# A change to a kernel

A Trainium2 kernel in raw Bass. Each change is traced through the code before it is run; then its result is given, and at the end why.

## The inputs

From the reference program:

~~~python
kernel_name = 'mk_conv_seq_d2_conv_nchw256_r2_78722a'
~~~

The reference program's inputs, by name, type and shape:

~~~text
x: float32 [16, 128, 32, 32]
L0_conv_ln1_g: float32 [128]
L0_conv_ln1_b: float32 [128]
L0_conv_qkv_w: float32 [384, 128]
L0_conv_qkv_b: float32 [384]
L0_conv_proj_w: float32 [128, 128]
L0_conv_proj_b: float32 [128]
L0_conv_rpb_table: float32 [225, 8]
L0_conv_ln2_g: float32 [128]
L0_conv_ln2_b: float32 [128]
L0_conv_w1: float32 [512, 128]
L0_conv_b1: float32 [512]
L0_conv_w2: float32 [128, 512]
L0_conv_b2: float32 [128]
L0_conv_rpi: int32 [64, 64]
L1_conv_in_w: float32 [128, 128, 1, 1]
L1_conv_in_b: float32 [128]
L1_conv_out_w: float32 [128, 128, 1, 1]
L1_conv_out_b: float32 [128]
L1_conv_dilh_w: float32 [128, 1, 1, 7]
L1_conv_dilv_w: float32 [128, 1, 7, 1]
L1_conv_pyr_w: float32 [4, 32, 4, 3, 3]
L1_conv_pyr_b: float32 [4, 32]
L1_conv_fuse_w: float32 [128, 1, 1, 1]
L1_conv_fuse_b: float32 [128]
L1_conv_dw11_w: float32 [128, 1, 1, 1]
L1_conv_dw11_b: float32 [128]
L1_conv_cr_w: float32 [3, 128, 1, 3, 3]
L1_conv_cr_b: float32 [3, 128]
L1_conv_batt_w1: float32 [16, 128, 1, 1]
L1_conv_batt_b1: float32 [16]
L1_conv_batt_w2: float32 [5, 16, 1, 1]
L1_conv_batt_b2: float32 [5]
L1_conv_conv_w: float32 [128, 128, 1, 1]
L1_conv_conv_b: float32 [128]
L1_conv_fac_w: float32 [128, 128, 1, 1]
L1_conv_fac_b: float32 [128]
L1_conv_fgm_w1: float32 [128, 128, 1, 1]
L1_conv_fgm_b1: float32 [128]
L1_conv_fgm_w2: float32 [128, 128, 1, 1]
L1_conv_fgm_b2: float32 [128]
L1_conv_fgm_alpha: float32 [128, 1, 1]
L1_conv_fgm_beta: float32 [128, 1, 1]
L1_conv_fgm_boost: float32 [128, 1, 1]
L1_conv_vis_w: float32 [1, 128, 3, 3]
L1_conv_vis_b: float32 [1]
L1_conv_base_weights: float32 [5]
~~~

## The kernel

This version passes the check below. Parts that the changes do not touch are left out, as marked.

~~~python
from contextlib import ExitStack
import numpy as np
import concourse.bass as bass
from concourse import mybir
F32 = mybir.dt.float32
I32 = mybir.dt.int32
ALU = mybir.AluOpType
ACT = mybir.ActivationFunctionType
AX = mybir.AxisListType
IMAGES, C, SIDE = 16, 128, 32
TOK = SIDE * SIDE
P = 128
CH = TOK // P
HALF = TOK // 2
WS, HEADS = 8, 8
WT = WS * WS
HD = C // HEADS
WIN = TOK // WT
PAIRS = WIN // 2
HP = HEADS // 2
VW = 2 * HD + 2
# ... lines 22 to 27 left out
GIVEN = {0: (22, 3), 1: (28, 2)}
# ... lines 29 to 102 left out
def swin_conv_kernel(nc, x, cols, rows, mats, cons, rel_index, out):
    with ExitStack() as ctx:
        def sb(name, *free, dt=F32):
            return ctx.enter_context(nc.sbuf_tensor(name, [P, *free], dt))
        def sem(name):
            return ctx.enter_context(nc.semaphore(name))
        cons_sb, cols_sb, mats_sb = sb("cons_sb", NCONS), sb("cols_sb", NCOLS), sb("mats_sb", NMATS)
        rows_sb = sb("rows_sb", NROWS)
        def con(name):
            at, width = CONS[name]
            return cons_sb[:, at:at + width]
        def col(name, k=0):
            return cols_sb[:, COLS[name][0] + k:COLS[name][0] + k + 1]
# ... lines 116 to 134 left out
        boost = sb("boost", CH, C)
        base = sb("base", ROUTES)
        half_vis_b = sb("half_vis_b", 1)
# ... lines 138 to 144 stand in the diff
        resT = sb("resT", CH, C)
# ... lines 146 to 152 stand in the diff
        score = sb("score", 3, HEADS, WT)
        probT = sb("probT", 2, HP, P)
        stats1, mv1, std1, rstd1 = sb("stats1", CH, 6), sb("mv1", CH, 2), sb("std1", CH), sb("rstd1", CH)
        shift1, shift2 = sb("shift1", CH), sb("shift2", CH)
        nT1 = sb("nT1", CH, C)
        stats2, mv2, std2, rstd2 = sb("stats2", CH, 6), sb("mv2", CH, 2), sb("std2", CH), sb("rstd2", CH)
        row_max = sb("row_max", 3, HEADS)
        inverse = sb("inverse", 2, HEADS)
        attn_tok = sb("attn_tok", 2, C)
        xm = sb("xm", TOK)
        act = sb("act", SIDE, SIDE)
        hor, ver, pyr = sb("hor", S1, S1), sb("ver", S1, S1), sb("pyr", S1, S1)
        hv, py = sb("hv", SIDE, SIDE), sb("py", SIDE, SIDE)
# ... lines 166 to 170 left out
        fa, fb, fc, fd, xe, xo = (fft[:, k] for k in range(6))
# ... lines 172 to 192 left out
        bank = [ctx.enter_context(nc.psum_tensor(f"bank{i}", [P, HALF], F32)) for i in range(8)]
# ... lines 194 to 208 left out
        rel_rows_sb = sem("rel_rows_sb")
        setup_dve = sem("setup_dve")
# ... lines 211 to 217 stand in the diff
        ln1_std = sem("ln1_std")
        ln1_inv = sem("ln1_inv")
        nT_sb = sem("nT_sb")
        res_sb = sem("res_sb")
        nT_ps = sem("nT_ps")
        nC_sb = sem("nC_sb")
# ... lines 224 to 228 left out
        v_ps = sem("v_ps")
        v_sb = sem("v_sb")
        s_ps = sem("s_ps")
        s_biased = sem("s_biased")
# ... lines 233 to 239 left out
        oT_sb = sem("oT_sb")
# ... lines 241 to 251 left out
        xm_sb = sem("xm_sb")
# ... lines 253 to 278 left out
        pyr_sb = sem("pyr_sb")
        pyr_stacked = sem("pyr_stacked")
        pyc_ps = sem("pyc_ps")
        py_sb = sem("py_sb")
        xe_sb = sem("xe_sb")
# ... lines 284 to 289 stand in the diff
        t_sb = sem("t_sb")
        r1_ps = sem("r1_ps")
        r1_sb = sem("r1_sb")
        w_ps = sem("w_ps")
        w_sb = sem("w_sb")
        r2_ps = sem("r2_ps")
        ge_sb = sem("ge_sb")
        go_sb = sem("go_sb")
# ... lines 298 to 301 left out
        ae_ps = sem("ae_ps")
        ae_sb = sem("ae_sb")
        ao_ps = sem("ao_ps")
        ao_sb = sem("ao_sb")
        te_ps = sem("te_ps")
        te_sb = sem("te_sb")
        to_ps = sem("to_ps")
        to_sb = sem("to_sb")
        be_ps = sem("be_ps")
        be_sb = sem("be_sb")
        bo_ps = sem("bo_ps")
# ... lines 313 to 324 left out
        def natural_windows(ap, a):
            return ap.rearrange("p (a r b s) -> p a b r s", a=4, r=WS, b=4)[:, a]
        def windows(ap, a):
            return ap[:, 256 * a:256 * a + 256].rearrange("p (b r s) -> p b r s", b=4, r=WS)
# ... lines 329 to 335 left out
        def _(sp):
            sp.dma_start(mats_sb[:], mats).then_inc(loaded, 16)
            sp.dma_start(cols_sb[:], cols).then_inc(loaded, 16)
            sp.dma_start(cons_sb[:], cons).then_inc(loaded, 16)
            sp.dma_start(rows_sb[:], rows.broadcast_to([P, NROWS])).then_inc(loaded, 16)
            sp.dma_start(x_in[:], x[0]).then_inc(x_loaded, 16)
            index = k_heads_flat[:, 0:WT * WT].bitcast(I32)
            low, high = slice(0, WT * WT // 2), slice(WT * WT // 2, WT * WT)
# ... lines 344 to 350 stand in the diff
            def spread_edge(n):
                sp.wait_ge(z_copied, n + 1)
                for k in range(2):
                    sp.dma_start(z_half(k), z_sb[32 * k:32 * k + 9].rearrange("p h w -> p (h w)"))\
                      .then_inc(z_out, 16)
                sp.wait_ge(z_out, 32 * n + 32)
                for y in range(3):
                    taps = bass.AP(z_dram, y * (3 * GRID1 + S1), [[S1, SIDE], [GRID1 + 1, 3], [1, SIDE]])
                    sp.dma_start(z_rows[0:SIDE, 3 * y:3 * y + 3], taps).then_inc(z_in, 16)
            def widen_edge(n):
                sp.wait_ge(edge_tanhed, n + 1)
                sp.dma_start(edge_dram[:], edge_rows[0:SIDE]).then_inc(edge_out, 16)
                sp.wait_ge(edge_out, 16 * n + 16)
                sp.dma_start(edge.rearrange("p h w -> p (h w)"), bass.AP(edge_dram, 0, [[0, P], [1, TOK]]))\
                  .then_inc(edge_sb, 16)
            def stack_pyramid(n):
                sp.wait_ge(pyr_sb, 2 * n + 2)
                sp.wait_ge(given_sb, 2 * n + 2)
# ... lines 369 to 371 left out
                for s in range(3):
                    part = slice(32 * s, 32 * s + 32)
                    for j in range(4):
                        own = flat[32 * j:32 * j + 32]
                        if j not in GIVEN:
                            sp.dma_start(pyr_stack[part, j, 0:end], own[:, s:s + end]).then_inc(pyr_stacked, 16)
                            continue
                        first, tile = GIVEN[j]
                        low = (1 + first) * S1
                        sp.dma_start(pyr_stack[part, j, 0:low - s], own[:, s:low]).then_inc(pyr_stacked, 16)
                        sp.dma_start(pyr_stack[part, j, low - s:end], given[32 * tile:32 * tile + 32, 0:end - low + s])\
                          .then_inc(pyr_stacked, 16)
            def store(n):
                sp.wait_ge(out_sb, 2 * n + 2)
                sp.dma_start(out[n], y_out[:]).then_inc(stored, 16)
            def spread_keys(i):
                sp.wait_ge(k_sb, 2 * i + 2)
                for h in range(HEADS):
                    part = slice(HD * h, HD * h + HD)
                    sp.dma_start(k_heads[part, h].rearrange("p w k -> p (w k)"), kC[part, :]).then_inc(kh_dma, 16)
            sp.wait_ge(z_zeroed, 1)
            for at in (0, 33 * S1):
                sp.dma_start(bass.AP(z_dram, at, [[GRID1, 9], [1, S1]]), z_sb[0:9, 0]).then_inc(z_rim, 16)
            sp.wait_ge(z_rim, 32)
            load(1)
            sp.wait_ge(zeroed, 1)
# ... lines 398 to 418 left out
            sp.wait_ge(stored, 16 * IMAGES)
        @block.tensor
        def _(pe):
            def turn4(dst, src, k):
                for c in range(4):
                    at = (4 * k + c) * P
                    last = pe.transpose(dst[:, c * P:(c + 1) * P], src[:, at:at + P], ident)
                return last
            def multiply4(dst, src, k, weights, first=None):
                for c in range(4):
                    at = (4 * k + c) * P
# ... lines 430 to 439 stand in the diff
            def key_products(i, k, b):
                pe.wait_ge(nC_sb, 2 * i + k + 1)
                pe.matmul(bank[b][:], w_qkv[:, C:2 * C], nC1[:, HALF * k:HALF * k + HALF],
                          start=True, stop=True).then_inc(k_ps, 1)
            def query_products(i, k, b):
                pe.wait_ge(nC_sb, 2 * i + k + 1)
                pe.matmul(bank[b][:], w_qkv[:, 0:C], nC1[:, HALF * k:HALF * k + HALF],
                          start=True, stop=True).then_inc(q_ps, 1)
            def v(i, k, b):
                wv = w_qkv[:, 2 * C:3 * C].rearrange("p (g e d) -> p e g d", g=HP, e=2)
                for w in range(8):
                    t = nC1[:, (8 * k + w) * WT:(8 * k + w + 1) * WT]
# ... lines 452 to 455 left out
            def scores(i, j):
# ... lines 457 to 459 left out
                else:
                    pe.wait_ge(s_biased, 8 * i + j)
                for e in range(2):
                    w = 2 * j + e
# ... lines 464 to 473 stand in the diff
                    last = pe.transpose(bank[0][:, g * P:(g + 1) * P],
                                        score[:, j % 3, 2 * g:2 * g + 2].rearrange("p h k -> p (h k)"), ident)
                last.then_inc(pT_ps, 1)
            def values(i, j):
                pe.wait_ge(pT_sb, 8 * i + j + 1)
                if j >= 2:
                    pe.wait_ge(oT_sb, 8 * i + j - 1)
                ps = bank[(1, 3)[j % 2]]
                for g in range(HP):
                    for e in range(2):
                        last = pe.matmul(ps[64 * e:64 * e + 64, VW * g:VW * g + VW],
                                         probT[:, j % 2, g, e * WT:(e + 1) * WT],
                                         v_pair[:, 2 * j + e, g].rearrange("p e d -> p (e d)"), start=True, stop=True)
                last.then_inc(o_ps, 1)
# ... lines 488 to 498 stand in the diff
                multiply4(bank[2 - 2 * k], attn_out, k, w_proj).then_inc(proj_ps, 1)
            def n2_transposes(i, k):
# ... lines 501 to 503 left out
                turn4(bank[1 - k], nT_flat, k).then_inc(n2T_ps, 1)
            def up(i, t):
# ... lines 506 to 509 left out
                elif t == 1:
                    pe.wait_ge(oT_sb, 8 * i + 8)
                elif t == 2:
# ... lines 513 to 561 left out
            def in_conv(n, fronts):
                for k in range(2):
                    pe.wait_ge(xm_sb, 2 * n + k + 1)
# ... lines 565 to 567 left out
            def gap_products(n):
                pe.wait_ge(gap_sb, n + 1)
                pe.wait_ge(v_sb, 2 * n + 2)
# ... lines 571 to 578 left out
            def edge_products(n):
                pe.wait_ge(act_sb, 2 * n + 2)
                pe.wait_ge(v_sb, 2 * n + 2)
# ... lines 582 to 597 left out
            def pyramid_pieces():
# ... lines 599 to 603 left out
                while any(chains):
                    tile = min((g for g in range(4) if chains[g]), key=lambda g: busy[g])
                    d, first, end, t = chains[tile].pop(0)
# ... lines 607 to 616 left out
            def pyramid(n, part):
                pe.wait_ge(act_sb, 2 * n + 2)
                pe.wait_ge(xm_sb, 2 * n + 2)
                begin, until = (PYR_TIME * PYR_PARTS[part + k] for k in range(2))
                for at, tile, d, first, t, y0, y1, x0, x1, low, final in PYR_PIECES:
# ... lines 622 to 624 left out
                    to = bank[4 if first == 0 else 5 if tile == d else 3].rearrange("p (h w) -> p h w", w=SIDE)
                    to = to[32 * tile:32 * tile + 32, y0 - first:y1 - first, x0:x1]
# ... lines 627 to 630 left out
                    elif final:
                        last.then_inc(pyr_high_ps, 1)
            def x2_conv(n):
                for k in range(2):
                    pe.wait_ge(z_copied, n + 1)
                    pe.wait_ge(out_sb, 2 * n)
# ... lines 637 to 646 stand in the diff
                    turn4(bank[6 + k], fb, k).then_inc(t_ps, 1)
            def part_products(dst, parts, k):
                for c in range(4):
                    for q in range(4):
                        a, r = divmod(4 * (4 * k + c) + q, 2)
                        at = SIDE * (r if a == 0 else a + 1)
                        last = pe.matmul(dst[32 * q:32 * q + 32, c * P:(c + 1) * P], parts[:, at:at + SIDE],
                                         w1_scaled[:], start=True, stop=True)
                return last
            def r_even(n):
                for k in range(2):
                    pe.wait_ge(xe_sb, n + 1)
                    pe.wait_ge(xs_sb, 2 * n + 2)
                    pe.wait_ge(h_sb, 2 * n + k + 1)
                    part_products(bank[4 + k], xe, k).then_inc(r1_ps, 1)
            def dft_columns(n):
                for k in range(2):
                    pe.wait_ge(t_sb, 2 * n + k + 1)
                    if k == 0:
                        pe.matmul(bank[6][:, 0:P], con("dft_w0"), fa[:, 0:P], start=True, stop=True)
                        last = pe.matmul(bank[6][:, P:4 * P], con("dft_w"), fa[:, P:4 * P], start=True, stop=True)
                    else:
                        last = pe.matmul(bank[7][:], con("dft_w"), fa[:, 4 * P:8 * P], start=True, stop=True)
                    last.then_inc(w_ps, 1)
            def r_odd(n):
                for k in range(2):
                    pe.wait_ge(xo_sb, n + 1)
# ... lines 674 to 687 stand in the diff
                    turn4(bank[6 + k], fa, k).then_inc(te_ps, 1)
            def turn_odd(n):
                for k in range(2):
# ... lines 691 to 703 stand in the diff
                    pe.matmul(bank[6 + k][:], mat("out"), relu[:, HALF * k:HALF * k + HALF],
                              start=True, stop=True).then_inc(out_ps, 1)
            def conv_early(n, j):
                if j == 1:
                    pyramid(n, 4)
                elif j == 2:
                    dft_rows(n)
                elif j == 3:
                    r_even(n)
                elif j == 5:
                    inverse_even(n)
                elif j == 6:
                    turn_even(n)
                elif j == 7:
                    last_even(n)
            def conv_late(n, j):
                if j == 0:
                    pyramid(n, 3)
                elif j == 1:
                    x2_conv(n)
                elif j == 2:
                    turn_spectrum(n)
                elif j == 3:
                    dft_columns(n)
                elif j == 4:
                    r_odd(n)
                elif j == 5:
# ... lines 731 to 758 stand in the diff
                mlp(i, None, f)
            def both(n, i, f, late):
# ... lines 761 to 763 left out
                edge_products(n)
# ... lines 765 to 777 stand in the diff
                        pe.wait_ge(z_copied, n + 1)
# ... lines 779 to 796 stand in the diff
                n2_transposes(i, 0)
# ... lines 798 to 830 left out
            def bias_rows(half):
                pe.wait_ge(onehot_ready, 2 * half + 2)
# ... lines 833 to 838 left out
            def bias_turns(half):
                pe.wait_ge(rel_rows_sb, half + 1)
                pe.wait_ge(xT_sb, 2)
# ... lines 842 to 871 left out
        def _(dve):
            dve.memset(ones[:], 1.0)
            dve.memset(eps[:], LN_EPS)
            def norm_stats(source, stats, mv, done, chunks=range(CH)):
# ... lines 876 to 880 left out
                last.then_inc(done, 1)
            def invert(mv, std, rstd, shift, done, part):
                dve.reciprocal(rstd[:, part], std[:, part])
                dve.drain()
                dve.scalar_tensor_tensor(shift[:, part], mv[:, part, 0], -1.0, rstd[:, part], ALU.mult, ALU.mult)\
                   .then_inc(done, 1)
            def norm1_stats(i, k):
                dve.wait_ge(xT_sb, 2 * i + k + 1)
                norm_stats(lambda c: xT[:, c], stats1, mv1, ln1_var, range(4 * k, 4 * k + 4))
# ... lines 890 to 892 left out
            def bias_max(i, j):
# ... lines 894 to 896 left out
                dve.tensor_tensor(score[:, j % 3].rearrange("p h k -> p (h k)"), bank[2][:], rel_bias[:],
                                  ALU.add).then_inc(s_biased, 1)
# ... lines 899 to 904 left out
            def scale_values(i, j):
                dve.wait_ge(o_ps, 8 * i + j + 1)
                ps = bank[(1, 3)[j % 2]][:, 0:HP * VW].rearrange("p (h d) -> p h d", d=HD + 1)
# ... lines 908 to 912 left out
            def residual_stats(i, k):
                dve.wait_ge(proj_ps, 2 * i + k + 1)
                dve.wait_ge(res_sb, i + 1)
# ... lines 916 to 993 left out
            def taps(n, which):
                for t in which:
                    a, k = divmod(t, 9)
                    src = (hor, ver)[a][:, k // 3:k // 3 + SIDE, k % 3:k % 3 + SIDE]
# ... lines 998 to 1005 left out
            def r_even_bias(n):
                for k in range(2):
                    dve.wait_ge(r1_ps, 2 * n + k + 1)
                    dve.tensor_tensor(fc[:, HALF * k:HALF * k + HALF].rearrange("p (g c) -> p g c", g=4),
                                      bank[4 + k].rearrange("p (g c) -> p g c", g=4),
                                      two_b1[:].unsqueeze(1).broadcast_to([P, 4, C]), ALU.add).then_inc(r1_sb, 1)
            def boosted(n):
# ... lines 1013 to 1017 left out
                last.then_inc(w_sb, 1)
                dve.drain()
                dve.tensor_tensor(fb[0:1, 0:C], fb[0:1, 0:C], dc_b2[0:1], ALU.add).then_inc(w_sb, 1)
            def even_product(n):
                dve.drain()
                dve.tensor_tensor(fc, fc, fb, ALU.mult).then_inc(ge_sb, 1)
            def odd_product(n):
                dve.drain()
                for k in range(2):
                    h = slice(HALF * k, HALF * k + HALF)
                    dve.wait_ge(r2_ps, 2 * n + k + 1)
                    dve.tensor_tensor(fd[:, h], bank[4 + k][:], fb[:, h], ALU.mult).then_inc(go_sb, 1)
# ... lines 1030 to 1043 left out
            def mix_pyramid(n):
                dve.drain()
                dve.tensor_tensor(py[:], py[:], grid(xm[:]), ALU.add).then_inc(pyramid_mixed, 1)
# ... lines 1047 to 1050 left out
            def square_sum(n):
                dve.wait_ge(be_sb, 2 * n + 2)
                dve.wait_ge(bo_sb, 2 * n + 2)
                dve.tensor_tensor(fa, fa, fb, ALU.add).then_inc(sq_sb, 1)
# ... lines 1055 to 1061 left out
            def conv_slot(n, j):
                if j == 0:
                    odd_part(n)
                elif j == 1:
                    mix_input(n)
                    sum_edge(n)
                elif j == 2:
                    mix_magnitudes(n)
                elif j == 3:
                    r_even_bias(n)
                elif j == 4:
                    boosted(n)
                    even_product(n)
                elif j == 5:
                    odd_product(n)
# ... lines 1077 to 1082 stand in the diff
                    if j + 2 < PAIRS:
# ... lines 1084 to 1091 stand in the diff
                norm1(f)
            def both(n, i, f, late):
                bias_max(i, 0)
                if late is not None:
# ... lines 1096 to 1098 left out
                if late is not None:
                    add_magnitude(late)
                attention_vectors(n)
                if late is not None:
# ... lines 1103 to 1108 left out
                odd_part(n)
                for j in range(1, PAIRS):
# ... lines 1111 to 1116 stand in the diff
                        r_even_bias(n)
                    if j + 2 < PAIRS:
                        bias_max(i, j + 2)
                    if j == 1:
                        sum_edge(n)
# ... lines 1122 to 1129 stand in the diff
                taps(n, range(SLOT_TAPS[PAIRS], SLOT_TAPS[PAIRS + 1]))
# ... lines 1131 to 1138 stand in the diff
                gate_pyramid(n)
                mix_pyramid(n)
# ... lines 1141 to 1177 left out
            def onehot(half):
                part = slice(half * WT * WT // 2, (half + 1) * WT * WT // 2)
# ... lines 1180 to 1190 left out
            for half in range(2):
                dve.wait_ge(rel_ps, half + 1)
# ... lines 1193 to 1217 left out
            for half in range(2):
                for u in range(2):
                    dve.wait_ge(rel_ps, 3 + 2 * half + u)
                    of = rel_banks[2 * half + u].rearrange("p (r g h) -> p h g r", r=4, g=4)
                    dve.tensor_copy(to[:, half, u], of[:, 0:HEADS])
            dve.drain()
            dve.sem_inc(setup_dve, 1)
# ... lines 1225 to 1229 left out
            conv_only(IMAGES - 1)
        @block.scalar
# ... lines 1232 to 1245 stand in the diff
                act_.wait_ge(ln1_var, 2 * i + 2)
                act_.activation(std1[:], mv1[:, :, 1], ACT.Sqrt, bias=eps[:]).then_inc(ln1_std, 1)
            def deviation2(i, k):
                act_.wait_ge(ln2_var, 2 * i + k + 1)
                act_.activation(std2[:, 4 * k:4 * k + 4], mv2[:, 4 * k:4 * k + 4, 1], ACT.Sqrt, bias=eps[:])\
                    .then_inc(ln2_std, 1)
            def normalise(dst, source, rstd, shift, chunks, done):
                for c in chunks:
                    last = act_.activation(dst[:, c], source[:, c], ACT.Identity, bias=shift[:, c:c + 1],
                                           scale=rstd[:, c:c + 1])
                last.then_inc(done, 1)
            def normalise1(i):
                act_.wait_ge(ln1_inv, i + 1)
                for k in range(2):
                    normalise(nT1, xT, rstd1, shift1, range(4 * k, 4 * k + 4), nT_sb)
# ... lines 1261 to 1263 left out
            def copy(dst, src):
                return act_.activation(dst, src, ACT.Copy)
            def half(ap, k):
# ... lines 1267 to 1279 stand in the diff
                act_.wait_ge(k_ps, 2 * i + k + 1)
                act_.wait_ge(kh_dma, 16 * HEADS * i)
                act_.activation(kC[:, HALF * k:HALF * k + HALF], bank[b][:], ACT.Identity, bias=fold_b[:, 1:2])\
                    .then_inc(k_sb, 1)
            def v_copy(i, k, b):
                act_.wait_ge(v_ps, 2 * i + k + 1)
                for e in range(2):
                    dst = v_pair[64 * e:64 * e + 64, 8 * k:8 * k + 8, :, e, 0:HD].rearrange("p w g d -> p (w g) d")
                    src = bank[b][64 * e:64 * e + 64, :].rearrange("p (w d) -> p w d", d=HD)
                    last = act_.activation(dst, src, ACT.Copy)
                last.then_inc(v_sb, 1)
# ... lines 1291 to 1294 left out
            def prob_copy(i, j):
                act_.wait_ge(pT_ps, 8 * i + j + 1)
                act_.activation(probT[:, j % 2].rearrange("p g t -> p (g t)"), bank[0][:], ACT.Copy)\
# ... lines 1298 to 1305 stand in the diff
                    k, m = divmod(t, FC)
                    act_.wait_ge(up_ps, 8 * i + t + 1)
                    act_.activation(hidden[:, m, HALF * k:HALF * k + HALF], bank[(2, 3, 1, 0, 2, 3, 1, 2)[t]][:],
                                    ACT.Gelu, bias=fold_b[:, 3 + m:4 + m]).then_inc(up_sb, 1)
                    if f is not None:
                        if t == 3:
                            normalise1(f)
                        elif t == 5:
                            n_copy(f, 0, 4)
                            n_copy(f, 1, 5)
                        elif t == 6:
                            keys(f, 0, 6)
                            keys(f, 1, 7)
                        elif t == 7:
# ... lines 1320 to 1336 left out
            def edge_products_copy(n):
                act_.wait_ge(z_ps, n + 1)
                act_.wait_ge(z_out, 32 * n)
                act_.activation(z_sb[0:64, :, 1:1 + SIDE], bank[7][0:64].rearrange("p (h w) -> p h w", w=SIDE),
                                ACT.Copy).then_inc(z_copied, 1)
# ... lines 1342 to 1347 left out
            def edge_tanh(n):
                act_.wait_ge(edge_summed, n + 1)
                act_.wait_ge(edge_out, 16 * n)
                act_.activation(edge_rows[0:SIDE], edge_sum[0:SIDE], ACT.Tanh, bias=half_vis_b[0:SIDE], scale=0.5)\
                    .then_inc(edge_tanhed, 1)
            def edge_cuts(n):
# ... lines 1354 to 1356 left out
                act_.activation(edge_cut[:], edge[:], ACT.Identity, bias=mix[:, 2, 1:2], scale=mix[:, 2, 0:1])\
                    .then_inc(cut_sb, 1)
            def first_tap(n):
                act_.wait_ge(axis_sb, 2 * n + 1)
                act_.wait_ge(cw_sb, n + 1)
                act_.activation(hv[:], hor[:, 0:SIDE, 0:SIDE], ACT.Identity, bias=hv_bias[:], scale=mix[:, 0, 0:1])\
                    .then_inc(tap_sb, 1)
            def swin_out(i, k):
# ... lines 1365 to 1374 stand in the diff
                act_.activation(pyr[:, 1 + 16 * k:17 + 16 * k, 1:1 + SIDE],
                                bank[4 + k].rearrange("p (h w) -> p h w", w=SIDE), ACT.Identity, bias=fuse_bias[:],
                                scale=col("fuse_w")).then_inc(pyr_sb, 1)
            def given_copy(n):
                act_.wait_ge(pyr_high_ps, 4 * n + 4)
                for first, tile in GIVEN.values():
                    part, count = slice(32 * tile, 32 * tile + 32), SIDE - first
                    act_.activation(pyr_given[part, 0:count, 1:1 + SIDE],
                                    bank[3][part, 0:count * SIDE].rearrange("p (h w) -> p h w", w=SIDE), ACT.Identity,
                                    bias=given_bias[part], scale=col("given_w")[part]).then_inc(given_sb, 1)
            def other_order(dst, k):
# ... lines 1386 to 1393 stand in the diff
                    copy(half(fa, k), bank[6 + k][:]).then_inc(x2_sb, 1)
# ... lines 1395 to 1401 stand in the diff
                    copy(half(fa, k), bank[6 + k][:]).then_inc(t_sb, 1)
# ... lines 1403 to 1414 stand in the diff
                    copy(half(fc, k), bank[6 + k][:]).then_inc(te_sb, 1)
            def turn_odd_copy(n):
                for k in range(2):
                    act_.wait_ge(to_ps, 2 * n + k + 1)
                    copy(half(fd, k), bank[4 + k][:]).then_inc(to_sb, 1)
            def square_even(n):
                for k in range(2):
                    act_.wait_ge(be_ps, 2 * n + k + 1)
                    square(fa, bank[6 + k], k).then_inc(be_sb, 1)
            def square_odd(n):
                for k in range(2):
                    act_.wait_ge(bo_ps, 2 * n + k + 1)
                    square(fb, bank[4 + k], k).then_inc(bo_sb, 1)
            def magnitude(n):
                act_.wait_ge(sq_sb, n + 1)
                act_.activation(fa, fa, ACT.Sqrt).then_inc(mag_sb, 1)
            def rectify(n):
                act_.wait_ge(mixed_sb, n + 1)
                act_.activation(grid(relu), hv[:], ACT.Relu, bias=mix[:, 3, 1:2]).then_inc(relu_sb, 1)
            def out_copy(n):
                for k in range(2):
                    act_.wait_ge(out_ps, 2 * n + k + 1)
                    act_.wait_ge(stored, 16 * n)
                    act_.activation(y_out[:, HALF * k:HALF * k + HALF], bank[6 + k][:], ACT.Identity,
                                    bias=col("out_b")).then_inc(out_sb, 1)
# ... lines 1440 to 1453 left out
            def conv_late(n, j):
# ... lines 1455 to 1458 left out
                elif j == 2:
                    spectrum_turn_copy(n)
                elif j == 5:
                    inverse_odd_copy(n)
                elif j == 6:
                    turn_odd_copy(n)
                    edge_cuts(n)
# ... lines 1466 to 1483 stand in the diff
                deviation2(i, 1)
                normalise2(i, 1)
# ... lines 1486 to 1488 left out
            def both(n, i, f, late):
                in_gelu(n)
                magnitudes(n)
# ... lines 1492 to 1497 stand in the diff
                route_exponent(n)
                for j in range(PAIRS):
# ... lines 1500 to 1502 left out
                        value_copy(i, j - 2)
# ... lines 1504 to 1521 stand in the diff
                normalise2(i, 1)
                n2_copy(i, 0)
                magnitude(n)
                if f is not None:
# ... lines 1526 to 1528 left out
            def conv_only(n):
# ... lines 1530 to 1540 left out
                square_odd(n)
# ... lines 1542 to 1548 stand in the diff
            normalise1(0)
# ... lines 1550 to 1566 left out
        def _(pool):
            pool.memset(z_sb[:], 0.0)
            pool.drain()
            pool.sem_inc(z_zeroed, 1)
# ... lines 1571 to 1582 left out
            pool.sem_inc(zeroed, 1)
            pool.wait_ge(setup_dve, 1)
            def residual_in(i):
                pool.wait_ge(xT_sb, 2 * i + 2)
                pool.sem_inc(pool_turns)
                pool.wait_ge(x1_sb, 2 * i)
                pool.sem_inc(pool_turns)
                pool.tensor_tensor(resT[:], xT[:], proj_shift[:].unsqueeze(1).broadcast_to([P, CH, C]), ALU.add)\
                    .then_inc(res_sb, 1)
# ... lines 1592 to 1594 left out
            def axis_conv(n, a, offsets):
                dst, name = ((hor, "dilh"), (ver, "dilv"))[a]
                body = dst[:, 1:1 + SIDE, 1:1 + SIDE]
                for off in offsets:
                    weight = col(name, off // AXIS_DIL + mid)
                    if off == 0:
                        pool.wait_ge(act_sb, 2 * n + 2)
                        pool.sem_inc(pool_turns)
                        pool.wait_ge(hv_sb, n)
                        pool.sem_inc(pool_turns)
# ... lines 1605 to 1607 left out
                    if a == 0:
                        part = (slice(None), slice(None), slice(lo, hi))
                        of = act_in[:, :, lo + off:hi + off]
                    else:
                        part = (slice(None), slice(lo, hi))
# ... lines 1613 to 1714 left out
~~~

## The check

Each version is built for the chip and then run in the instruction-level simulator with its race detector on. The run must end, and the outputs must be finite and agree with the reference within bounds. A version can fail by a data race, a semaphore race, a deadlock, NaN or inf, wrong values, a read of memory that it has not written, or a refusal by the build. The simulator fills memory that was never written with NaN and refuses most reads of bytes that still belong to an earlier tile.

## Change 1, to the kernel above

~~~diff
--- before.py
+++ after.py
@@ -138,7 +138,6 @@
         dc_b2 = sb("dc_b2", P)
         tiny = sb("tiny", 8)
         x_in = sb("x_in", TOK)
-        xw = sb("xw", TOK)
         attn_out = sb("attn_out", TOK)
         nC1 = attn_out
         x1T = sb("x1T", CH, C)
@@ -146,7 +145,7 @@
         nT = sb("nT", CH, C)
         nC = sb("nC", TOK)
         qC, kC = sb("qC", TOK), sb("kC", TOK)
-        xT = qC.rearrange("p (c d) -> p c d", c=CH)
+        xT = sb("xT", CH, C)
         k_heads = sb("k_heads", HEADS, WIN, WT)
         k_heads_flat = k_heads.rearrange("p h w k -> p (h w k)")
         v_pair = sb("v_pair", WIN, HP, 2, HD + 1)
@@ -211,7 +210,6 @@
         x_loaded = sem("x_loaded")
         stored = sem("stored")
         pool_turns = sem("pool_turns")
-        xw_ready = sem("xw_ready")
         xT_ps = sem("xT_ps")
         xT_sb = sem("xT_sb")
         ln1_var = sem("ln1_var")
@@ -284,6 +282,7 @@
         xo_sb = sem("xo_sb")
         x2_ps = sem("x2_ps")
         x2_sb = sem("x2_sb")
+        pe_turns = sem("pe_turns")
         h_ps = sem("h_ps")
         h_sb = sem("h_sb")
         t_ps = sem("t_ps")
@@ -344,7 +343,7 @@
             sp.dma_start(index[:, low], rel_index[:, low].broadcast_to([P, WT * WT // 2])).then_inc(index_low, 16)
             sp.dma_start(index[:, high], rel_index[:, high].broadcast_to([P, WT * WT // 2])).then_inc(index_high, 16)
             def load(i):
-                sp.wait_ge(xw_ready, i)
+                sp.wait_ge(xT_ps, 2 * i)
                 sp.dma_start(x_in[:], x[i]).then_inc(x_loaded, 16)
             def z_half(k):
                 return bass.AP(z_dram, S1 * (1 + 16 * k), [[GRID1, 9], [1, 16 * S1]])
@@ -430,10 +429,21 @@
                     rhs = first if first is not None and at == 0 else weights
                     last = pe.matmul(dst[:, c * P:(c + 1) * P], src[:, at:at + P], rhs, start=True, stop=True)
                 return last
+            def multiply_tiles(first_bank, src, weights, done, first=None):
+                pe.sem_inc(pe_turns)
+                for c in range(CH):
+                    for q in range(2):
+                        part = slice(64 * q, 64 * q + 64)
+                        rhs = (first if first is not None and c == 0 else weights)[part, part]
+                        for m in range(2):
+                            last = pe.matmul(bank[first_bank + q][64 * m:64 * m + 64, 64 * c:64 * c + 64],
+                                             src[part, c * P + 64 * m:c * P + 64 * m + 64], rhs, start=True, stop=True)
+                        if c == CH - 1:
+                            last.then_inc(done, 1)
             nT_flat, nT1_flat = nT[:].rearrange("p c d -> p (c d)"), nT1[:].rearrange("p c d -> p (c d)")
             def x_transposes(i, k, b):
-                pe.wait_ge(xw_ready, i + 1)
-                turn4(bank[b], xw, k).then_inc(xT_ps, 1)
+                pe.wait_ge(x_loaded, 16 * i + 16)
+                turn4(bank[b], x_in, k).then_inc(xT_ps, 1)
             def n_transposes(i, k, b):
                 pe.wait_ge(nT_sb, 2 * i + k + 1)
                 turn4(bank[b], nT1_flat, k).then_inc(nT_ps, 1)
@@ -464,10 +474,12 @@
                     last = pe.matmul(bank[2][64 * e:64 * e + 64, :], qC[:, w * WT:(w + 1) * WT],
                                      k_heads[:, :, w], start=True, stop=True)
                 last.then_inc(s_ps, 1)
-            def prob_transposes(i, j):
+            def prob_transposes(i, j, f):
                 pe.wait_ge(s_exp, 8 * i + j + 1)
                 if j == 0:
                     pe.wait_ge(v_sb, 2 * i + 2)
+                    if f is not None:
+                        pe.wait_ge(xT_sb, 2 * f + 2)
                 else:
                     pe.wait_ge(pT_sb, 8 * i + j)
                 for g in range(HP):
@@ -488,11 +500,9 @@
             def value_turn(i, j):
                 pe.wait_ge(o_scaled, 8 * i + j + 1)
                 pe.transpose(bank[(1, 3)[j % 2]][:, 3 * P:4 * P], attn_tok[:, j % 2], ident).then_inc(oT_ps, 1)
-            def project(i, k, f=None):
+            def project(i, k):
                 pe.wait_ge(oT_sb, 8 * i + 4 * k + 4)
-                if k == 0 and f is not None:
-                    pe.wait_ge(xT_sb, 2 * f + 1)
-                elif k == 0:
+                if k == 0:
                     pe.wait_ge(s_biased, 8 * i + 8)
                 else:
                     pe.wait_ge(pT_sb, 8 * i + 8)
@@ -637,10 +647,9 @@
                     pe.wait_ge(xs_sb, 2 * n + 1)
                     multiply4(bank[6 + k], xs, k, w2_scaled[:]).then_inc(x2_ps, 1)
             def dft_rows(n):
-                for k in range(2):
-                    pe.wait_ge(x2_sb, 2 * n + k + 1)
-                    pe.wait_ge(pyr_sb, 2 * n + k + 1)
-                    multiply4(bank[4 + k], fa, k, con("dft_h")).then_inc(h_ps, 1)
+                pe.wait_ge(x2_sb, 2 * n + 2)
+                pe.wait_ge(pyr_sb, 2 * n + 2)
+                multiply_tiles(4, fa, con("dft_h"), h_ps)
             def turn_spectrum(n):
                 for k in range(2):
                     pe.wait_ge(h_sb, 2 * n + 2)
@@ -674,14 +683,12 @@
                     pe.wait_ge(r1_sb, 2 * n + k + 1)
                     part_products(bank[4 + k], xo, k).then_inc(r2_ps, 1)
             def inverse_even(n):
-                for k in range(2):
-                    pe.wait_ge(ge_sb, n + 1)
-                    pe.wait_ge(w_sb, 2 * n + 2)
-                    multiply4(bank[6 + k], fc, k, con("even"), con("even0")).then_inc(ae_ps, 1)
+                pe.wait_ge(ge_sb, n + 1)
+                pe.wait_ge(w_sb, 2 * n + 2)
+                multiply_tiles(6, fc, con("even"), ae_ps, con("even0"))
             def inverse_odd(n):
-                for k in range(2):
-                    pe.wait_ge(go_sb, 2 * n + k + 1)
-                    multiply4(bank[4 + k], fd, k, con("odd"), con("odd0")).then_inc(ao_ps, 1)
+                pe.wait_ge(go_sb, 2 * n + 2)
+                multiply_tiles(4, fd, con("odd"), ao_ps, con("odd0"))
             def turn_even(n):
                 for k in range(2):
                     pe.wait_ge(ae_sb, 2 * n + 2)
@@ -691,13 +698,11 @@
                     pe.wait_ge(ao_sb, 2 * n + 2)
                     turn4(bank[4 + k], fb, k).then_inc(to_ps, 1)
             def last_even(n):
-                for k in range(2):
-                    pe.wait_ge(te_sb, 2 * n + k + 1)
-                    multiply4(bank[6 + k], fc, k, con("idft_h")).then_inc(be_ps, 1)
+                pe.wait_ge(te_sb, 2 * n + 2)
+                multiply_tiles(6, fc, con("idft_h"), be_ps)
             def last_odd(n):
-                for k in range(2):
-                    pe.wait_ge(to_sb, 2 * n + k + 1)
-                    multiply4(bank[4 + k], fd, k, con("idft_h")).then_inc(bo_ps, 1)
+                pe.wait_ge(to_sb, 2 * n + 2)
+                multiply_tiles(4, fd, con("idft_h"), bo_ps)
             def out_conv(n):
                 for k in range(2):
                     pe.wait_ge(relu_sb, n + 1)
@@ -731,28 +736,21 @@
                     inverse_odd(n)
                 elif j == 6:
                     turn_odd(n)
-            def next_turns(i, f, k):
-                if k == 0:
-                    pe.wait_ge(s_biased, 8 * i + 8)
-                else:
-                    pe.wait_ge(oT_sb, 8 * i + 7)
-                x_transposes(f, k, 2 - k)
             def swin_rest(i, f):
                 scores(i, 0)
                 scores(i, 1)
+                x_transposes(f, 0, 0)
+                x_transposes(f, 1, 1)
                 for j in range(PAIRS):
                     if j + 2 < PAIRS:
                         scores(i, j + 2)
-                    prob_transposes(i, j)
+                    prob_transposes(i, j, f)
                     if j >= 2:
                         value_turn(i, j - 2)
-                    if j == 6:
-                        next_turns(i, f, 0)
                     values(i, j)
                 value_turn(i, 6)
-                project(i, 0, f)
+                project(i, 0)
                 value_turn(i, 7)
-                next_turns(i, f, 1)
                 project(i, 1)
                 n2_transposes(i, 0)
                 n2_transposes(i, 1)
@@ -765,13 +763,16 @@
                 pyramid(n, 0)
                 gap_products(n)
                 pyramid(n, 1)
+                if f is not None:
+                    x_transposes(f, 0, 0)
+                    x_transposes(f, 1, 1)
                 mid_products(n)
                 pyramid(n, 2)
                 for j in range(PAIRS):
                     conv_early(n, j)
                     if j + 2 < PAIRS:
                         scores(i, j + 2)
-                    prob_transposes(i, j)
+                    prob_transposes(i, j, f)
                     if j >= 2:
                         value_turn(i, j - 2)
                     if j == 0 and late is not None:
@@ -779,18 +780,14 @@
                         pe.wait_ge(xs_sb, 2 * n + 1)
                         out_conv(late)
                     conv_late(n, j)
-                    if j == 6 and f is not None:
-                        next_turns(i, f, 0)
-                    elif j == 7:
-                        project(i, 0, f)
+                    if j == 7:
+                        project(i, 0)
                     if j == 1:
                         pe.wait_ge(given_sb, 2 * n + 2)
                     values(i, j)
                 value_turn(i, 6)
                 last_odd(n)
                 value_turn(i, 7)
-                if f is not None:
-                    next_turns(i, f, 1)
                 project(i, 1)
                 pyramid_conv(n, 0)
                 pyramid_conv(n, 1)
@@ -1077,6 +1074,8 @@
             def swin_rest(i, f):
                 bias_max(i, 0)
                 bias_max(i, 1)
+                norm1_stats(f, 0)
+                norm1_stats(f, 1)
                 for j in range(PAIRS):
                     if j > 0:
                         scale_values(i, j - 1)
@@ -1084,8 +1083,6 @@
                         bias_max(i, j + 2)
                 scale_values(i, 7)
                 residual_stats(i, 0)
-                norm1_stats(f, 0)
-                norm1_stats(f, 1)
                 norm2(i, 0)
                 residual_stats(i, 1)
                 norm2(i, 1)
@@ -1111,6 +1108,8 @@
                     if j in (4, 5):
                         conv_slot(n, j)
                     scale_values(i, j - 1)
+                    if j in (1, 2) and f is not None:
+                        norm1_stats(f, j - 1)
                     if j == 1:
                         mix_input(n)
                     elif j == 3:
@@ -1122,8 +1121,6 @@
                     elif j == 2:
                         mix_magnitudes(n)
                     taps(n, range(SLOT_TAPS[j], SLOT_TAPS[j + 1]))
-                if f is not None:
-                    norm1_stats(f, 0)
                 scale_values(i, 7)
                 residual_stats(i, 0)
                 norm2(i, 0)
@@ -1131,8 +1128,6 @@
                 residual_stats(i, 1)
                 norm2(i, 1)
                 square_sum(n)
-                if f is not None:
-                    norm1_stats(f, 1)
                 taps(n, range(SLOT_TAPS[PAIRS + 1], SLOT_TAPS[PAIRS + 2]))
                 if f is not None:
                     norm1(f)
@@ -1232,14 +1227,9 @@
         def _(act_):
             act_.wait_ge(setup_z, 1)
             act_.activation(base[:], base[:], ACT.Exp).then_inc(setup_exp, 1)
-            def to_windows(i):
-                act_.wait_ge(x_loaded, 16 * i + 16)
-                act_.wait_ge(xT_ps, 2 * i)
-                for a in range(4):
-                    last = act_.activation(windows(xw[:], a), natural_windows(x_in[:], a), ACT.Copy)
-                last.then_inc(xw_ready, 1)
             def x_copy(i, k, b):
                 act_.wait_ge(xT_ps, 2 * i + k + 1)
+                act_.wait_ge(res_sb, i)
                 act_.activation(xT[:, 4 * k:4 * k + 4].rearrange("p c d -> p (c d)"), bank[b][:], ACT.Copy)\
                     .then_inc(xT_sb, 1)
             def deviation1(i):
@@ -1267,13 +1257,16 @@
                 return ap[:, HALF * k:HALF * k + HALF]
             def n_copy(i, k, b):
                 act_.wait_ge(nT_ps, 2 * i + k + 1)
-                copy(half(nC1, k), bank[b][:]).then_inc(nC_sb, 1)
+                for a in range(2):
+                    last = act_.activation(windows(nC1, 2 * k + a),
+                                           bank[b][:, 256 * a:256 * a + 256].rearrange("p (r b s) -> p b r s", r=WS, b=4),
+                                           ACT.Copy)
+                last.then_inc(nC_sb, 1)
             def n2_copy(i, k):
                 act_.wait_ge(n2T_ps, 2 * i + k + 1)
                 copy(half(nC, k), bank[1 - k][:]).then_inc(n2C_sb, 1)
             def queries(i, k, b):
                 act_.wait_ge(q_ps, 2 * i + k + 1)
-                act_.wait_ge(res_sb, i + 1)
                 act_.activation(qC[:, HALF * k:HALF * k + HALF], bank[b][:], ACT.Identity, bias=fold_b[:, 0:1])\
                     .then_inc(q_sb, 1)
             def keys(i, k, b):
@@ -1298,8 +1291,9 @@
                     .then_inc(pT_sb, 1)
             def value_copy(i, j):
                 act_.wait_ge(oT_ps, 8 * i + j + 1)
-                act_.activation(attn_out[:, P * j:P * j + P], bank[(1, 3)[j % 2]][:, 3 * P:4 * P], ACT.Copy)\
-                    .then_inc(oT_sb, 1)
+                act_.activation(natural_windows(attn_out, j // 2)[:, 2 * (j % 2):2 * (j % 2) + 2],
+                                bank[(1, 3)[j % 2]][:, 3 * P:4 * P].rearrange("p (b r s) -> p b r s", b=2, r=WS),
+                                ACT.Copy).then_inc(oT_sb, 1)
             def mlp_gelu(i, f):
                 act_.activation(first_gelu[:], ones[:, 0:1], ACT.Gelu)
                 for t in range(2 * FC):
@@ -1365,10 +1359,7 @@
                 act_.wait_ge(down_ps, 2 * i + k + 1)
                 act_.wait_ge(in_ps, 2 * i)
                 act_.wait_ge(pyramid_mixed, i)
-                for a in range(2):
-                    last = act_.activation(natural_windows(xm[:], 2 * k + a), windows(bank[(0, 3)[k]][:], a),
-                                           ACT.Identity, bias=col("b2"))
-                last.then_inc(xm_sb, 1)
+                act_.activation(half(xm, k), bank[(0, 3)[k]][:], ACT.Identity, bias=col("b2")).then_inc(xm_sb, 1)
             def pyr_copy(n, k):
                 act_.wait_ge((pyr_low_ps, pyr_high_ps)[k], 4 * n + 4)
                 act_.wait_ge(pyr_stacked, 16 * 18 * n)
@@ -1386,8 +1377,13 @@
                 return dst.rearrange("c (a b) -> c b a", b=SIDE)[:, 16 * k:16 * k + 16]
             def rows_of(ps):
                 return ps.rearrange("c (b a) -> c b a", a=SIDE)
+            def other_tile(dst, q):
+                return dst.rearrange("c (a g q l) -> c g q l a", g=CH, q=2, l=2)[:, :, q]
+            def tile_rows(ps):
+                return ps.rearrange("c (g l a) -> c g l a", l=2, a=SIDE)
             def square(dst, ps, k):
-                return act_.activation(half(dst, k), ps[:], ACT.Square)
+                return act_.activation(dst.rearrange("c (g q r) -> c g q r", q=2, r=64)[:, :, k],
+                                       ps.rearrange("c (g r) -> c g r", r=64), ACT.Square)
             def x2_copy(n):
                 for k in range(2):
                     act_.wait_ge(x2_ps, 2 * n + k + 1)
@@ -1395,7 +1391,7 @@
             def row_spectrum_copy(n):
                 for k in range(2):
                     act_.wait_ge(h_ps, 2 * n + k + 1)
-                    copy(other_order(fb, k), rows_of(bank[4 + k])).then_inc(h_sb, 1)
+                    copy(other_tile(fb, k), tile_rows(bank[4 + k])).then_inc(h_sb, 1)
             def spectrum_turn_copy(n):
                 for k in range(2):
                     act_.wait_ge(t_ps, 2 * n + k + 1)
@@ -1403,12 +1399,12 @@
             def inverse_even_copy(n):
                 for k in range(2):
                     act_.wait_ge(ae_ps, 2 * n + k + 1)
-                    copy(other_order(fa, k), rows_of(bank[6 + k])).then_inc(ae_sb, 1)
+                    copy(other_tile(fa, k), tile_rows(bank[6 + k])).then_inc(ae_sb, 1)
             def inverse_odd_copy(n):
                 act_.wait_ge(go_sb, 2 * n + 2)
                 for k in range(2):
                     act_.wait_ge(ao_ps, 2 * n + k + 1)
-                    copy(other_order(fb, k), rows_of(bank[4 + k])).then_inc(ao_sb, 1)
+                    copy(other_tile(fb, k), tile_rows(bank[4 + k])).then_inc(ao_sb, 1)
             def turn_even_copy(n):
                 for k in range(2):
                     act_.wait_ge(te_ps, 2 * n + k + 1)
@@ -1466,18 +1462,16 @@
             def swin_rest(i, f):
                 exponent(i, 0)
                 exponent(i, 1)
-                to_windows(f)
+                x_copy(f, 0, 0)
+                x_copy(f, 1, 1)
                 for j in range(PAIRS):
                     prob_copy(i, j)
                     if j >= 2:
                         value_copy(i, j - 2)
-                    if j == 6:
-                        x_copy(f, 0, 2)
                     if j + 2 < PAIRS:
                         exponent(i, j + 2)
                 value_copy(i, 6)
                 value_copy(i, 7)
-                x_copy(f, 1, 1)
                 deviation2(i, 0)
                 normalise2(i, 0)
                 deviation1(f)
@@ -1492,6 +1486,9 @@
                 edge_products_copy(n)
                 exponent(i, 0)
                 exponent(i, 1)
+                if f is not None:
+                    x_copy(f, 0, 0)
+                    x_copy(f, 1, 1)
                 route_tanh(n)
                 if late is not None:
                     rectify(late)
@@ -1504,18 +1501,11 @@
                     if j == 0 and late is not None:
                         out_copy(late)
                     conv_late(n, j)
-                    if f is not None:
-                        if j == 3:
-                            to_windows(f)
-                        elif j == 6:
-                            x_copy(f, 0, 2)
                     if j + 2 < PAIRS:
                         exponent(i, j + 2)
                 value_copy(i, 6)
                 square_odd(n)
                 value_copy(i, 7)
-                if f is not None:
-                    x_copy(f, 1, 1)
                 deviation2(i, 0)
                 normalise2(i, 0)
                 deviation2(i, 1)
@@ -1542,7 +1532,6 @@
                 magnitude(n)
                 rectify(n)
                 out_copy(n)
-            to_windows(0)
             for k in range(2):
                 x_copy(0, k, k)
             deviation1(0)
~~~

### Trace

1. The diff, in order.
- `xw` and `xw_ready` go. `xT` stops aliasing `qC` and gets its own 4 KiB. `pe_turns` is new.
- `load(i)` waits `xT_ps >= 2*i`.
- `multiply_tiles` is new: 64x64 tiles, row half q into bank `first_bank+q`.
- `x_transposes` reads `x_in` after `x_loaded`, now into banks 0 and 1 before the pair loop. `prob_transposes(i, 0, f)` waits `xT_sb 2f+2`.
- `project` loses its `xT_sb` wait.
- The DFT stages use `multiply_tiles`, and the copies use `other_tile`, `tile_rows` and a new `square`.
- DVE `norm1_stats` moves earlier.
- ACT: `to_windows` goes, `x_copy` waits `res_sb >= i`, `n_copy` windows its data, `queries` loses `res_sb`, `value_copy` writes natural order, `swin_out` copies plainly.

2. Space and semaphores: `xw` (4096 B per partition) leaves and `xT` (8*128*4 = 4096 B) arrives. One semaphore leaves and one arrives. Both totals are unchanged.

3. Loading. Is `x_in` overwritten while read? `load(1)` waits `xT_ps >= 2`, both transposes of image 0. `load(2)` waits 4. PE passes `x_loaded >= 16*i+16` before those transposes, so load i+1 cannot feed the count early. `load(1)` stands before `sp.wait_ge(zeroed, 1)`, and image 0 was loaded earlier on the same queue. The later SP sequence is left out. Its wait is now met by transposes placed before the loop rather than by `to_windows` at j=3. Where load(f) stands relative to `stack_pyramid(n)` cannot be seen.

4. Who orders `xT`? `x_copy(f)` overwrites image i's values, f = i+1. Pool reads them in `residual_in(i)`, whose increment makes `res_sb` i+1 = f, exactly the new wait. The old `queries(i)` already needed `res_sb >= i+1` in the preceding step, so the increment does not depend on later work. `normalise1(i)` is earlier on ACT, and ACT's wait on `nT_ps` in `n_copy(i)`, behind PE's wait on `nT_sb`, covers it. DVE statistics of i precede `ln1_var`, on which ACT waited. For f=1, `res_sb >= 1`.

5. `qC` without `res_sb`: Pool no longer reads these bytes. The remaining readers are `scores(i, ...)`, earlier in PE order than the products counted in `q_ps`; the Trainium skill's TensorE page says matmuls start and complete in program order. The removed wait protected nothing else.

6. Banks 0 and 1 in `swin_rest(0, 1)`. Transposes follow `scores(0,1)`, which waits `s_biased >= 1`. That increment stands after DVE's setup copies out of `rel_banks`. `x_copy` empties both, and `prob_transposes(0,0)` waits `xT_sb >= 2f+2 = 4` before bank 0 is reused; `values(0,0)` in bank 1 comes after that. Could `v_copy(0)` still be reading bank 0? The banks for `v` are left out; `keys` takes 6 and 7, and `edge_products`, which fills bank 7, waits on `v_sb`, which fits high banks.

7. Banks 0 and 1 in `both(0,1,2,...)`. `swin_out(0,0)` reads bank 0; the pyramid waits `xm_sb >= 2`, so it is finished. Bank 1's last MLP use, t=6, is read by a GELU earlier on ACT than `xm_sb`. Do gap or mid products occupy bank 0? The old `prob_transposes` itself entered bank 0 with only `s_exp` and `v_sb`, both earlier on ACT than the route work, so a mid result live there would have been unprotected. For bank 1 the same inference is weaker, and the deciding lines are left out.

8. Can the early copies deadlock? ACT order: `edge_products_copy`, `exponent` 0 and 1, `x_copy`, `route_tanh`. PE reaches the transposes after edge, pyramid parts 0 and 1 and gap; the visible waits are `act_sb`, `xm_sb`, `gap_sb`, `v_sb`. None printed needs `route_tanh`. DVE asks for `xT_sb` only at j=1 and 2. In `swin_rest`, DVE does `bias_max` 0 and 1 first, so `exponent` is fed before `norm1_stats` waits. No printed cycle appears.

9. Token order. Bank column in `n_copy` is 256a + 32r + 8b + s, viewed `p (r b s) -> p b r s`; destination is window b, place 8r+s, window row 2k+a. Correct for k=0,a=0 and k=1,a=1. `value_copy` j=0 writes row 0, windows 0 and 1; j=3 row 1, windows 2 and 3; j=7 row 3, windows 2 and 3. `project(i,0)` needs rows 0 and 1, j=0..3, and waits `oT_sb >= 8i+4`. The residual, `xm` and the plain `swin_out` are all natural. `attn_out` aliases `nC1`, but the products of image i precede its value turns on PE, and `project(i)` precedes the next `nT_ps`.

10. `multiply_tiles` values. Old output column is 128c + 64q + r; now it is bank q, column 64c + r. `tile_rows` reads 64g + 32l + a and `other_tile` writes 32a + 4g + 2q + l. The old order sent row b = 4g+2q+l, column a, to 32a + b: identical. For g=7, q=1, l=1, b is 31. `square` restores (g q r) likewise. Are dropped off-diagonal blocks zero? The constants are left out. `divmod(..., 2)` in `part_products` pairs 32-value rows as real and imaginary parts, so complex column transforms need 64-blocks, and the row transform 32. `first` applies at c=0 for both q, as `at == 0` did.

11. Its hardware rules. The Trainium skill's PSUM page warns that different row tiles may not write one bank at the same time. Here q=0 owns `first_bank` and q=1 the next; the m tiles are column tiles on disjoint partitions. All groups are single `start=True` writes, so cleared bits harm no sum. Operands start at partitions 0 or 64.

12. Its completion. `done` rises at c=7, m=1 for q=0, then q=1. All earlier writes of that bank precede it. `dft_rows` waits `pyr_sb 2n+2`, clearing banks 4 and 5; `inverse_odd` waits `go_sb 2n+2`, both bank reads by DVE; `last_even` and `last_odd` wait for both copies. Destinations differ from the operand still being read: fa to fb, fc to fa, fd to fb. Those totals were already demanded by the old k=1 trips.

13. `project(i,0)` in bank 2: `s_biased >= 8i+8` means the last DVE read is done, and the transposes no longer use it. `mv1` for f is written after DVE itself waited on `ln1_std` of i, so ACT's read is over.

14. Weighing: no printed line yields a certain fault. The riskiest new access is the write of banks 0 and 1 before the pair loop, closed behind by `pe.wait_ge(xT_sb, 2 * f + 2)` and in front by `s_biased` and `xm_sb`. Unseen gap banks and SP order leave some doubt. The forecast is a pass.

Verdict before the run: it passes the check (chance of passing: 79 in 100).

### Result

The version failed with a data race.

~~~text
PsumBankConflict: PSUM bank conflict (core 0): PE WRITE(bank0) and the earlier Activation READ(bank0) both use PSUM bank 0, partitions 0-31, and nothing orders them: the earlier instruction is Activation instruction #21 and engine PE is only synchronized with Activation instructions through #20.
Prior Instruction I-4631 : ACT Activation wait:S[v_ps]>=1 out=[dt.float32@v_pair_set:[[2176, 64], [34, 32], [1, 16]]] in=[dt.float32@bank0_set:[[512, 64], [1, 512]], 0, 1, 0] func=ActivationFunctionType.Copy 
Current Instruction I-465 :  PE Matmult wait:S[x_loaded]>=32 out=[dt.float32@bank0_set:[[512, 128], [1, 128]]] in=[dt.float32@cons_sb_set:[[1162, 128], [1, 128]], dt.float32@x_in_set:[[1024, 128], [1, 128]]] start_tensor_calc=True stop_tensor_calc=True is_transpose=True tile_size=(128, 128) tile_position=(0, 0) 
~~~

## Trying a fix

The PE write is the first transpose of `x_transposes(1, 0, 0)`: it waits `x_loaded>=32` and writes `bank0`. The earlier reader, Activation instruction #21, waits `v_ps>=1` and is the `e == 0` half of `v_copy` for image 0, k = 0; PE knows ACT only through #20. `v_sb` rises only after the `e == 1` half. Step 6 raised this question and settled it by inference. The change moved the transposes before the pair loop, while `pe.wait_ge(v_sb, 2 * i + 2)` stays behind them in `prob_transposes`. In `both`, the printed wait is `v_sb >= 2 * n + 2`, likely one image short for i = n + 1. One repair is to supply v_sb of the previous image before either transpose. Inside `x_transposes(f)` that is `2 * f`, which serves both callers and is zero for image 0.

~~~diff
--- before.py
+++ after.py
@@ -443,4 +443,5 @@
             nT_flat, nT1_flat = nT[:].rearrange("p c d -> p (c d)"), nT1[:].rearrange("p c d -> p (c d)")
             def x_transposes(i, k, b):
+                pe.wait_ge(v_sb, 2 * i)
                 pe.wait_ge(x_loaded, 16 * i + 16)
                 turn4(bank[b], x_in, k).then_inc(xT_ps, 1)
~~~

For f = i + 1 the count 2f asks for both `v_copy` calls of image i, so the bank 0 read ends before the transpose. The same total is demanded soon after by `prob_transposes(i, 0, f)`, and no printed line between produces v, so a deadlock is unlikely. No space or semaphore is added. What remains is a hidden second fault: a gap result in bank 1, or the left-out order of loads on SP. A pass is more likely than not. Chance of passing: 76 in 100.

The patched version passed the check.

The run confirms that v_sb of the previous image, awaited before both transposes, orders the bank; the patched version was not run on a chip. It cures the fault and keeps the early transposes. They can no longer overlap the value copies. That `both` needed the wait is not established: "likely one image short" rests on left-out lines, and `pyramid` already waits `xm_sb >= 2 * n + 2`, which likely follows those copies.

## Why change 1 failed

The rule comes from the message and from the Trainium skill's PSUM page: a TensorE write and a ScalarE read of one bank and quadrant must be ordered. Before the change, nothing printed wrote bank 0 between image 0's value copies and `prob_transposes(0, 0)`, whose `v_sb` wait stood in front of its writes.

On a chip an overlap raises `PSUM_COLLISION` and spoils the read, and an earlier transpose would overwrite values not yet copied. Whether the timing overlaps there is not run.

The trace in hindsight. Step 6 went wrong. It asked the right question, "Could `v_copy(0)` still be reading bank 0?", then answered from the banks of other work. `keys(f, 0, 6)` belongs to the prefetch in `mlp_gelu`, not to image 0's first products. `edge_products` waits `v_sb >= 2n+2` for image n, which says nothing about which bank image 0 used. The printed clue was `pe.wait_ge(v_sb, 2 * i + 2)` at `j == 0`, directly before the probability transposes, which the passing kernel writes into bank 0. Neither `x_loaded` nor `s_biased >= 1` reports a value copy.

Step 7 named `v_sb` as an entry guard of bank 0 but did not ask whether the transposes still stood behind it. In `both`, the printed `v_sb` waits ahead of the new transposes concern image n, not i. The patched version waits there too, so its run does not show whether the order was missing there.

Step 14 repeated the error by naming `s_biased` among the closing lines in front.

To carry over. When a PSUM write moves ahead of a helper that used to enter the same bank first, list that helper's waits and check that each one that guards the bank still precedes the new write, or that another wait gives the same order. Do this separately for the first image, whose banks may differ from the steady state.
